# A change to a kernel

A Trainium2 kernel in raw Bass. Each change is traced through the code before it is run; then its result is given, and at the end why.

## The inputs

From the reference program:

~~~python
kernel_name = 'mk_gnn_preln_d4_gnn_r8_254a35'
~~~

The reference program's inputs, by name, type and shape:

~~~text
x: float32 [6250, 64]
src: int32 [206250]
dst: int32 [206250]
edge_attr_32: float32 [206250, 32]
L0_gnn_W: float32 [64, 64]
L0_gnn_beta: float32 [1]
L2_gnn_WM1: float32 [64, 128]
L2_gnn_bM1: float32 [128]
L2_gnn_WM2: float32 [128, 128]
L2_gnn_bM2: float32 [128]
L2_gnn_WM3: float32 [128, 64]
L2_gnn_bM3: float32 [64]
L2_gnn_WU1: float32 [128, 128]
L2_gnn_bU1: float32 [128]
L2_gnn_WU2: float32 [128, 128]
L2_gnn_bU2: float32 [128]
L2_gnn_WU3: float32 [128, 64]
L2_gnn_bU3: float32 [64]
L3_gnn_W1: float32 [96, 64]
L3_gnn_b1: float32 [64]
L3_gnn_W2: float32 [64, 64]
L3_gnn_b2: float32 [64]
L3_gnn_gamma: float32 [64]
L3_gnn_beta: float32 [64]
~~~

## The kernel

This version passes the check below. Parts that the changes do not touch are left out, as marked.

~~~python
from contextlib import ExitStack
import concourse.bass as bass
from concourse import mybir
P = 128
D = 64
EF = 32
H = 128
N = 6250
E = 206250
NT = -(-N // P)
NP = NT * P
HB = 4
NG = 4
AHEAD = 2
BT = NG * HB
# ... lines 16 to 18 left out
T = NB * BT
# ... lines 20 to 23 left out
TW = D + 2
ACC = NP + P
PAD_DST = 16384
SPAN = 32
# ... lines 28 to 43 left out
LN_EPS = 1e-5
# ... lines 45 to 49 left out
I32 = mybir.dt.int32
U32 = mybir.dt.uint32
BF16 = mybir.dt.bfloat16
F16 = mybir.dt.float16
AX_X = mybir.AxisListType.X
# ... lines 55 to 60 stand in the diff
NBK = NT // BK
assert NBK * BK == NT and NBK < 8 and BK * (D + 1) <= 512
assert 2 * SPAN < RING + 2 and RING_KEYS // 2 < 2048 - NT
def gnn_kernel(nc, x, src, dst, edge_t, beta, rows, cols, w0t, wm1, wm2, wm3, wu1, wu2, wu3, w1, w2, b2, out):
    ctx = ExitStack()
    with ctx:
        def sb(name, shape, dt=F32):
            return ctx.enter_context(nc.sbuf_tensor(name, shape, dt))
        table = nc.dram_tensor("node_table", [NP, TW], F32, kind="Internal").ap()
# ... lines 70 to 74 left out
        ident = sb("ident", [P, P])
# ... lines 76 to 82 left out
        wm1_sb = sb("wm1_sb", [D, H])
        wm2_sb = sb("wm2_sb", [H, H])
        wm3_sb = sb("wm3_sb", [H, D])
        wu1_sb = sb("wu1_sb", [D, 2, H])
        wu2_sb = sb("wu2_sb", [H, H])
        wu3_sb = sb("wu3_sb", [H, D])
        w1a_sb = sb("w1a_sb", [D, D])
# ... lines 90 to 97 left out
        score = sb("score", [P, T])
        base_row = sb("base_row", [1, (NG + LATE) * HB + T], I32)
        group_row = sb("group_row", [1, NG + LATE + T // HB], I32)
        x_sb = sb("x_sb", [P, NT, D])
        h_sb = sb("h_sb", [P, NT, TW])
        tmp = sb("tmp", [P, NT, D])
        stat = sb("stat", [P, 4, NT])
        count = sb("count", [P, NT])
        acc_all = sb("acc_all", [P, ACC])
        acc = acc_all[0:D + 1, :]
        hT = sb("hT", [D, ACC])
        ps = ctx.enter_context(nc.psum_tensor("ps", [P, 8, 512], F32))
        stages = [0]
        class Stage:
# ... lines 112 to 118 left out
            def sem(self, name):
                self.sems.append(nc.alloc_semaphore(name=self.tag + name))
                return self.sems[-1]
            def sb(self, name, shape, dt=F32):
                return self.ctx.enter_context(nc.sbuf_tensor(self.tag + name, shape, dt))
            def start(self):
                self.idle = self.sem("idle")
# ... lines 126 to 131 left out
        def linker(eng, sem):
            done = [0]
            def link(ins, n=1):
                done[0] += n
                ins.then_inc(sem, n)
                eng.wait_ge(sem, done[0])
            return link
        def on_engine(eng, engines, fast, slow):
            flag = nc.values_load(regular[0:1, 0:1], engines=engines, min_val=0, max_val=1,
                                  skip_runtime_bounds_check_because="a product of two comparisons")
            with eng.If(flag):
                fast()
            with eng.Else():
                slow()
        def load_indices():
            with Stage() as s:
                src_raw, dst_raw = s.sb("src_raw", [P, TBS, P], I32), s.sb("dst_raw", [P, TBS, P], I32)
                src_f, dst_f = s.sb("src_f", [P, TBS, P]), s.sb("dst_f", [P, TBS, P])
                first = s.sb("first", [P, T])
                below = s.sb("below", [P, T])
                threshold = s.sb("threshold", [P, 8])
                before = s.sb("before", [P, 8])
# ... lines 154 to 166 left out
                def _(sp):
                    whole = TB * P * P
                    for raw, line in ((src_raw, src), (dst_raw, dst)):
                        sp.dma_start(raw[:, 0:TB, :], line[0:whole].rearrange("(k p e) -> p k e", p=P, e=P)).then_inc(edges_in, 16)
                        sp.dma_start(raw[0:TR, TB, :], line[whole:EP].rearrange("(p e) -> p e", e=P)).then_inc(edges_in, 16)
                    for to, what in loads:
                        sp.dma_start(to, what).then_inc(weights_in, 16)
                    sp.wait_ge(counted, 1)
                    sp.dma_start(tiles_before.rearrange("(b p) -> p b", p=CP), before[0:CP, :],
                                 allow_slow_non_contiguous=True).then_inc(row_out, 16)
                    sp.wait_ge(row_out, 16)
                    sp.dma_start(row[0:1, 0, :], tiles_before.rearrange("(a n) -> a n", a=1)).then_inc(row_back, 16)
                    sp.wait_ge(row_back, 16)
                    sp.wait_ge(weights_in, 16 * len(loads))
                @block.gpsimd
                def _(pool):
                    nc.gpsimd.memset(ident[:], 0.0).then_inc(zeroed, 1)
                    numbers = dict(allow_small_or_imprecise_dtypes=True)
                    nc.gpsimd.iota(iota[:], pattern=[[1, P]], base=0, channel_multiplier=0, **numbers)
                    nc.gpsimd.iota(iota_lo[:], pattern=[[1, P]], base=0, channel_multiplier=0, **numbers)
                    nc.gpsimd.iota(iota_key[:], pattern=[[1, RING_KEYS]], base=-(RING_KEYS // 2), channel_multiplier=0, **numbers)
                    nc.gpsimd.iota(threshold[:], pattern=[[CD * CP, 8]], base=0, channel_multiplier=CD, **numbers)
                    pool.wait_ge(zeroed, 1)
                    nc.gpsimd.affine_select(out=ident[:], in_=ident[:], compare_op=ALU.not_equal, fill=1.0,
                                            base=0, pattern=[[-1, P]], channel_multiplier=1).then_inc(consts, 1)
                    pool.wait_ge(first_row, 1)
                    nc.gpsimd.partition_broadcast(first[:], dst_cols[0:1, :], P).then_inc(spread, 1)
                @block.tensor
                def _(pe):
                    pe.wait_ge(consts, 1)
                    pe.wait_ge(floats, 2)
                    n = 0
                    for raw in (src_f, dst_f):
                        for k in range(TBS):
                            rows_in = P if k < TB else TR
                            if n >= 8:
                                pe.wait_ge(copied, n - 7)
                            nc.tensor.transpose(ps[:, n % 8, 0:rows_in], raw[0:rows_in, k, :], ident[0:rows_in, 0:rows_in]).then_inc(turned, 1)
                            n += 1
                @block.vector
                def _(dve):
                    link = linker(dve, dve_link)
                    nc.vector.memset(w0_sb[:, D:D + 1], 0.0)
# ... lines 210 to 218 stand in the diff
                        nc.vector.tensor_copy(f[:, 0:TB, :], raw[:, 0:TB, :])
                        nc.vector.tensor_copy(f[0:TR, TB, :], raw[0:TR, TB, :]).then_inc(floats, 1)
                    n = 0
                    for to in (src_cols, dst_cols):
                        for k in range(TBS):
                            cols_in = P if k < TB else TR
                            dve.wait_ge(turned, n + 1)
                            nc.vector.tensor_copy(to[:, k * P:k * P + cols_in], ps[:, n % 8, 0:cols_in]).then_inc(copied, 1)
                            n += 1
                    dve.wait_ge(copied, n)
                    dve.sem_inc(first_row, 1)
# ... lines 230 to 244 left out
                    dve.sem_inc(counted, 1)
# ... lines 246 to 258 left out
                    nc.vector.tensor_scalar(verdict[:, 1:2], verdict[:, 0:1], float(CT), None, ALU.is_le)
                    link(nc.vector.tensor_scalar(verdict[:, 3:4], verdict[:, 2:3], float(SPAN), None, ALU.is_lt))
                    link(nc.vector.tensor_tensor(regular[:], verdict[:, 1:2], verdict[:, 3:4], ALU.mult))
                    def from_group():
                        grouped = lambda a: a[:].rearrange("p (q g) -> p q g", g=HB)
# ... lines 264 to 282 stand in the diff
            return slice(b * BK, (b + 1) * BK)
        def node_products(weights, width, out_ready):
            for k in range(NT):
# ... lines 286 to 312 stand in the diff
                    dve.wait_ge(norm_root, 1)
# ... lines 314 to 331 stand in the diff
                    sp.dma_start(table.rearrange("(k p) d -> p k d", p=P), h_sb[:]).then_inc(stored, 16)
                    sp.wait_ge(stored, 16)
        def window_bases(engines, i, behind, span):
            clamped = "the setup clamps every start to the number of nodes"
            def load(row, at, n):
                at = row[0:1, at:at + n] if isinstance(i, int) else row[0:1, bass.ds(at, n)]
# ... lines 338 to 346 left out
        def gather(pool, i, h, stage, got, staged, gathered, batches):
            pool.wait_ge(staged[h], i + 1)
            pool.sem_inc(batches, 1)
# ... lines 350 to 355 left out
        def stage_indices(i, h, stage, rows_free, staged):
            rows_free(i, h)
            nc.scalar.copy(stage[:, h, :], src_cols[:, i * BT + h * HB:i * BT + (h + 1) * HB] if isinstance(i, int)
                           else src_cols[:, bass.ds(i * BT + h * HB, HB)]).then_inc(staged[h], 1)
        def attention_scores():
            with Stage() as s:
# ... lines 362 to 369 left out
                staged, gathered, turned, saved, dotted, used, kept, stored = (
                    per_group(n) for n in ("staged", "gathered", "turned", "saved", "dotted", "used", "kept", "stored"))
                batches, begun, summed = s.sem("batches"), s.sem("begun"), s.sem("summed")
                keyed, hot, counted, copied, localized = (s.sem(n) for n in ("keyed", "hot", "counted", "copied", "localized"))
# ... lines 374 to 379 left out
                def _(pool):
                    with pool.Fori(0, NB) as i:
                        for h in range(NG):
                            gather(pool, i, h, stage, got, staged, gathered, batches)
# ... lines 384 to 527 left out
                def _(pe):
                    on_engine(pe, PE_ENGINE, lambda: tensor(pe, SPAN), lambda: tensor(pe, P))
                @block.vector
                def _(dve):
                    on_engine(dve, DVE_ENGINE, lambda: vector(dve, SPAN), lambda: vector(dve, P))
        def attention_weights():
            with ExitStack() as tmp_ctx, Stage() as s:
                def tb(name, shape, dt=F32):
                    return tmp_ctx.enter_context(nc.sbuf_tensor(name, shape, dt))
# ... lines 537 to 547 left out
                dst_in, turned, copied, sent, back, dve_link, pe_go, pe_done, shifted, wexp, out_sent, back2, turned2 = (
# ... lines 549 to 576 left out
                def _(sp):
                    sp.dma_start(dst_i[:], dst.rearrange("(p j) -> p j", p=P)).then_inc(dst_in, 16)
                    sp.wait_ge(copied, TBS)
                    sp.dma_start(edge_line[0:whole].rearrange("(k p e) -> p k e", p=P, e=P), lines[:, 0:TB, :]).then_inc(sent, 16)
                    sp.dma_start(edge_line[whole:EP].rearrange("(p e) -> p e", e=P), lines[0:TR, TB, :]).then_inc(sent, 16)
                    sp.wait_ge(sent, 32)
                    sp.dma_start(value, edge_line.rearrange("(p j) -> p j", p=P)).then_inc(back, 16)
                    sp.wait_ge(copied, TBS + 1)
                    for n in range(4):
                        sp.dma_start(flat[0:1, n, 1:P + 1], line[n:n + 1, :]).then_inc(row_moved, 16)
                    sp.wait_ge(wexp, 1)
                    sp.dma_start(weight_line.rearrange("(p j) -> p j", p=P), run[:]).then_inc(out_sent, 16)
                    sp.wait_ge(out_sent, 16)
                    sp.dma_start(lines[:, 0:TB, :], weight_line[0:whole].rearrange("(k p e) -> p k e", p=P, e=P)).then_inc(back2, 16)
                    sp.dma_start(lines[0:TR, TB, :], weight_line[whole:EP].rearrange("(p e) -> p e", e=P)).then_inc(back2, 16)
                    sp.wait_ge(back2, 32)
                @block.scalar
                def _(act):
                    act.wait_ge(shifted, 1)
                    nc.scalar.activation(run[:], run[:], ACT.Exp).then_inc(wexp, 1)
                @block.vector
                def _(dve):
# ... lines 599 to 644 left out
                    for k in range(TBS):
                        n_in = P if k < TB else TR
                        dve.wait_ge(turned2, k + 1)
                        nc.vector.tensor_copy(score[:, k * P:k * P + n_in], ps[:, k % 8, 0:n_in]).then_inc(copied, 1)
        def general_sums(s, kind, width):
            per_group = lambda n: [s.sem(f"{n}_{h}") for h in range(NG)]
            got, onehot = s.sb("got", [P, 1 + (kind == "kept"), NG, HB, TW]), s.sb("onehot", [P, NG, HB, P])
# ... lines 652 to 655 left out
            ready, summed = (per_group(n) for n in ("ready", "summed"))
            rows_in = per_group("rows_in")
            if kind != "kept":
                staged, batches = per_group("staged"), s.sem("batches")
            if kind == "edge":
                joined, relued, edges_in, mapped = (per_group(n) for n in ("joined", "relued", "edges_in", "mapped"))
            added, hot = s.sem("added"), s.sem("hot")
            rows_used = joined if kind == "edge" else summed
            def each_step(eng, body):
                if kind == "kept":
                    with eng.Fori(0, NB // 2) as i:
                        for m in range(2):
                            body(i * 2 + m, m, i)
                    body(NB - 1, 0, NB // 2)
                else:
                    with eng.Fori(0, NB) as i:
                        body(i, 0, i)
            def wait_rows(eng, h, m, n):
                if kind == "kept":
# ... lines 675 to 680 stand in the diff
                        for h in range(NG):
                            gather(pool, i, h, stage, got[:, 0], staged, rows_in, batches)
            def scalar(act):
                def rows_free(i, h):
                    act.wait_ge(rows_used[h], i + 1)
# ... lines 686 to 694 left out
            def sync(sp):
                if kind == "kept":
                    HALF = BT * TW // 2
                    def load(i, m, half):
                        at = i * (2 * HALF) + half * HALF
                        sp.dma_start(got[:, m, 2 * half:2 * half + 2, :, :].rearrange("p h g f -> p (h g f)"),
                                     kept_rows[:, at:at + HALF] if isinstance(i, int) else kept_rows[:, bass.ds(at, HALF)]).then_inc(rows_in[m * 2 + half], 16)
# ... lines 702 to 717 left out
            def tensor(pe, span):
# ... lines 719 to 721 left out
                def step(i, m, n):
# ... lines 723 to 743 left out
            def vector(dve, span):
                for h in range(NG - LATE, NG):
                    nc.vector.memset(ps[0:width, NG + h, :], 0.0).then_inc(summed[h], 1)
                for h in range(NG - LATE):
                    dve.sem_inc(summed[h], 1)
                if kind == "edge":
                    for h in range(NG):
                        dve.sem_inc(joined[h], 1)
                nc.vector.memset(acc[0:width, :], 0.0).then_inc(added, ZERO)
                def add_sums(bases, count, h):
                    for g in range(1 if span == SPAN else HB):
                        window = acc[0:width, bass.ds(bases[g], span)]
                        dve.wait_ge(added, count + (g + ZERO))
                        nc.vector.tensor_tensor(window, window, ps[0:width, NG + h, g * span:(g + 1) * span],
                                                ALU.add).then_inc(added, HB if span == SPAN else 1)
                def step(i, m, n):
                    bases_of = window_bases(DVE_ENGINE, i, LATE, span)
                    for h in range(NG):
# ... lines 762 to 771 stand in the diff
                                last = nc.vector.tensor_scalar(onehot[:, h, g, :], iota[:], dloc[:, bass.ds(at, 1)], score[:, bass.ds(at, 1)],
                                                               ALU.is_equal, ALU.mult)
                            last.then_inc(ready[h], 1)
                        else:
                            one_hot(onehot, h, i, span).then_inc(ready[h], 1)
                        bases = bases_of(h)
                        if kind == "edge":
                            dve.wait_ge(mapped[h], i + 2)
                            wait_rows(dve, h, m, n)
                            nc.vector.tensor_tensor(msg[:, h, :, :], got[:, m, h, :, 0:D],
                                                    ps[:, h // 2, h % 2 * HB * D:(h % 2 + 1) * HB * D].rearrange("p (g d) -> p g d", d=D),
                                                    ALU.add).then_inc(joined[h], 1)
                        dve.wait_ge(summed[h - LATE], i + (1 + (h >= LATE)))
                        add_sums(bases, i * BT + h * HB, (h - LATE) % NG)
                each_step(dve, step)
                bases_of = window_bases(DVE_ENGINE, NB, LATE, span)
# ... lines 788 to 794 stand in the diff
                if late and not first:
                    late(w - 1 if isinstance(w, int) else i * 6 + (m - 1), (m + 1) % 2)
            for m in range(6):
                one(m, m, 0, first=(m == 0))
            with eng.Fori(1, NW // 6) as i:
# ... lines 800 to 805 left out
        def window_tail(s):
            sums = s.sb("sums", [P, 2, D + 1])
            product, held, turned, put = s.sem("product"), s.sem("held"), s.sem("turned"), s.sem("put")
            def turn(w, m):
                nc.tensor.wait_ge(held, w + 3)
                nc.tensor.wait_ge(put, w + 1)
                nc.tensor.transpose(ps[0:D + 1, 2 + m, 0:WD], sums[0:WD, m, :], ident[0:WD, 0:WD]).then_inc(turned, 1)
            def put_sums(act, w, m):
                act.wait_ge(turned, w + 3)
                nc.scalar.copy(acc[:, bass.ds(w * WD, WD)], ps[0:D + 1, 2 + m, 0:WD]).then_inc(put, 1)
            return sums, product, held, turned, put, turn, put_sums
        def count_windows(s, source, rest, spare):
            WIDE = SPLIT * D + 2
            strips = s.sb("strips", [P, STRIPS - 1, WD * NT], F16)
            parts = s.sb("parts", [P, NT, WIDE], BF16)
            sums, product, held, turned, put, turn, put_sums = window_tail(s)
# ... lines 822 to 842 left out
            def scalar(act):
                for counted in (product, put, held, turned):
                    act.sem_inc(counted, 2)
                each_window(act, lambda w, m, b, n: put_sums(act, w, m))
            def vector(dve):
# ... lines 848 to 855 left out
                def window(w, m, b, n):
                    dve.wait_ge(product, w + 3)
                    dve.wait_ge(turned, w + 1)
                    nc.vector.tensor_copy(sums[0:WD, m, :], ps[0:WD, m, 2 * D:3 * D + 1]).then_inc(added_up, 1)
                    for c in (1, 0):
                        dve.wait_ge(added_up, w * 2 + (2 - c))
                        nc.vector.tensor_tensor(sums[0:WD, m, 0:D], sums[0:WD, m, 0:D], ps[0:WD, m, c * D:(c + 1) * D], ALU.add).then_inc(held if c == 0 else added_up, 1)
                each_window(dve, window)
# ... lines 864 to 870 stand in the diff
                def nothing(eng):
                    return lambda: eng.sem_inc(s.idle, 1)
# ... lines 873 to 879 stand in the diff
                def _(act):
                    if kind == "table":
                        on_engine(act, [mybir.EngineType.Activation], lambda: fast_scalar(act), lambda: scalar(act))
                    else:
                        scalar(act)
                @block.sync
                def _(sp):
                    if kind == "table":
                        on_engine(sp, [mybir.EngineType.SP], lambda: fast_sync(sp), nothing(sp))
                    else:
                        sync(sp)
                @block.tensor
                def _(pe):
                    fast = (lambda: fast_tensor(pe)) if kind == "table" else (lambda: tensor(pe, SPAN))
                    on_engine(pe, PE_ENGINE, fast, lambda: tensor(pe, P))
                @block.vector
                def _(dve):
                    fast = (lambda: fast_vector(dve)) if kind == "table" else (lambda: vector(dve, SPAN))
                    on_engine(dve, DVE_ENGINE, fast, lambda: vector(dve, P))
        def add_attention():
            with Stage() as s:
                dve_link, var_ready, root, out_ready, table_ready, stored = (
                    s.sem(n) for n in ("dve_link", "var_ready", "root", "out_ready", "table_ready", "stored"))
                block = s.start()
                @block.tensor
                def _(pe):
                    node_products(w0_sb[:], D + 1, out_ready)
                @block.vector
                def _(dve):
                    link = linker(dve, dve_link)
                    for b in range(NBK):
                        dve.wait_ge(out_ready, b + 1)
                        last = nc.vector.tensor_scalar(stat[:, 0, of_bank(b)], bank(b, D + 1)[:, :, D], 1e-30, None, ALU.max)
                    link(last)
                    link(nc.vector.reciprocal(stat[:, 1, :], stat[:, 0, :]))
                    for b in range(NBK):
                        last = nc.vector.tensor_tensor(tmp[:, of_bank(b), :], bank(b, D + 1)[:, :, 0:D],
# ... lines 917 to 943 stand in the diff
                            last = nc.tensor.matmul(ps[:, n % 2, 0:wide], w, rows_of[0:D, c:c + wide], start=(j == 0), stop=(j == len(first) - 1))
                        last.then_inc(m1, 1)
                    if 1 <= n <= len(CH):
                        k, wide = n - 1, CH[n - 1][1]
# ... lines 948 to 950 left out
                        nc.tensor.matmul(ps[:, 2 + k % 2, 0:wide], second, hid[:, 0, k % 2, 0:wide], start=True, stop=True).then_inc(m2, 1)
                    if n >= 2:
                        k, wide = n - 2, CH[n - 2][1]
                        pe.wait_ge(a2, k + 1)
                        if k >= 2:
                            pe.wait_ge(t3, k - 1)
                        for q in range(wide // P):
# ... lines 958 to 964 stand in the diff
                        if n >= 2:
                            act.wait_ge(m2, n - 1)
                        nc.scalar.activation(hid[:, 0, n % 2, 0:wide], ps[:, n % 2, 0:wide], ACT.Relu, bias=cols_sb[:, bias:bias + 1]).then_inc(a1, 1)
                    if n >= 1:
                        k, wide = n - 1, CH[n - 1][1]
                        act.wait_ge(m2, k + 1)
# ... lines 971 to 981 stand in the diff
        def message_nodes():
            with Stage() as s:
                dve_link, var_ready, root, out_ready, stored, h_ready, turned, freed, table_ready = (
# ... lines 985 to 998 stand in the diff
                    link = linker(dve, dve_link)
                    for b in range(NBK):
                        dve.wait_ge(out_ready, b + 1)
# ... lines 1002 to 1009 stand in the diff
                @block.scalar
# ... lines 1011 to 1076 stand in the diff
                @block.vector
                def _(dve):
                    link = linker(dve, dve_link)
                    link(nc.vector.tensor_scalar(stat[:, 0, :], count[:], 1.0, None, ALU.max))
                    link(nc.vector.reciprocal(stat[:, 1, :], stat[:, 0, :]))
                    for b in range(NBK):
                        dve.wait_ge(out_ready, b + 1)
# ... lines 1084 to 1087 left out
                    wide = lambda i: stat[:, i, :].unsqueeze(2).to_broadcast([P, NT, D])
                    link(nc.vector.tensor_reduce(v(0), tmp[:], AX_X, ALU.add))
                    link(nc.vector.tensor_scalar(v(0), v(0), 1.0 / D, None, ALU.mult))
                    link(nc.vector.tensor_tensor(tmp[:], tmp[:], wide(0), ALU.subtract))
                    link(nc.vector.tensor_tensor(h_sb[:, :, 0:D], tmp[:], tmp[:], ALU.mult))
                    link(nc.vector.tensor_reduce(v(1), h_sb[:, :, 0:D], AX_X, ALU.add))
                    nc.vector.tensor_scalar(v(1), v(1), 1.0 / D, LN_EPS, ALU.mult, ALU.add).then_inc(var_ready, 1)
                    dve.wait_ge(root, 1)
# ... lines 1096 to 1112 stand in the diff
        attention_weights()
        sum_edges("kept", D + 1)
        add_attention()
        sum_edges("table", D + 1, source=h_sb[:, :, 0:D], rest=tmp[:], spare=tmp[:].rearrange("p k d -> p (k d)"))
        message_nodes()
# ... lines 1118 to 1153 left out
~~~

## The check

Each version is built for the chip and then run in the instruction-level simulator with its race detector on. The run must end, and the outputs must be finite and agree with the reference within bounds. A version can fail by a data race, a semaphore race, a deadlock, NaN or inf, wrong values, a read of memory that it has not written, or a refusal by the build. The simulator fills memory that was never written with NaN and refuses most reads of bytes that still belong to an earlier tile.

## Change 1, to the kernel above

~~~diff
--- before.py
+++ after.py
@@ -55,6 +55,7 @@
 PE_ENGINE = [mybir.EngineType.PE]
 DVE_ENGINE = [mybir.EngineType.DVE]
 SP_ENGINE = [mybir.EngineType.SP]
+POOL_ENGINE = [mybir.EngineType.Pool]
 ROWS = ["bM3", "bU3", "b1", "gamma", "beta3"]
 assert EP == T * P and E <= (T - HB) * P and NC == 7 * CP and sum(GROUP_CHUNKS) == CW and 2 * NW + 1 == NB and NW % 2 == 0 and NB % 2 == 1 and NW * WD <= ACC and NT % 2
 BK = 7
@@ -210,9 +211,8 @@
                     nc.vector.memset(w0_sb[D:D + 1, 0:D], 0.0)
                     nc.vector.memset(base_row[:], 0)
                     nc.vector.memset(group_row[:], 0)
-                    nc.vector.memset(score[:], 0.0)
                     nc.vector.memset(src_cols[:, T:], 0)
-                    link(nc.vector.memset(hT[:], 0.0))
+                    link(nc.vector.memset(hT[:, NP:], 0.0))
                     nc.vector.memset(w0_sb[D:D + 1, D:D + 1], 1.0)
                     dve.wait_ge(edges_in, 64)
                     for f, raw in ((src_f, src_raw), (dst_f, dst_raw)):
@@ -264,19 +264,26 @@
                         nc.vector.tensor_tensor(grouped(dloc), grouped(dst_cols), grouped(first)[:, :, 0:1].to_broadcast([P, T // HB, HB]),
                                                 ALU.subtract).then_inc(s.idle, 1)
                     on_engine(dve, DVE_ENGINE, from_group, lambda: dve.sem_inc(s.idle, 1))
-        def norm_relu(dve, link, act_in, act_out, at):
-            v = lambda i: stat[:, i, :]
-            wide = lambda i: stat[:, i, :].unsqueeze(2).to_broadcast([P, NT, D])
-            link(nc.vector.tensor_reduce(v(0), x_sb[:], AX_X, ALU.add))
+        def center(link, k, var_ready=None):
+            v = lambda i: stat[:, i, k]
+            wide = lambda i: v(i).unsqueeze(2).to_broadcast([P, k.stop - k.start, D])
+            link(nc.vector.tensor_reduce(v(0), x_sb[:, k, :], AX_X, ALU.add))
             link(nc.vector.tensor_scalar(v(0), v(0), 1.0 / D, None, ALU.mult))
-            link(nc.vector.tensor_tensor(tmp[:], x_sb[:], wide(0), ALU.subtract))
-            link(nc.vector.tensor_tensor(h_sb[:, :, 0:D], tmp[:], tmp[:], ALU.mult))
-            link(nc.vector.tensor_reduce(v(1), h_sb[:, :, 0:D], AX_X, ALU.add))
-            nc.vector.tensor_scalar(v(1), v(1), 1.0 / D, LN_EPS, ALU.mult, ALU.add).then_inc(act_in, 1)
-            dve.wait_ge(act_out, at)
-            link(nc.vector.reciprocal(v(2), v(1)))
-            link(nc.vector.tensor_tensor(tmp[:], tmp[:], wide(2), ALU.mult))
-            link(nc.vector.tensor_scalar(h_sb[:, :, 0:D], tmp[:], 0.0, None, ALU.max))
+            link(nc.vector.tensor_tensor(tmp[:, k, :], x_sb[:, k, :], wide(0), ALU.subtract))
+            link(nc.vector.tensor_tensor(h_sb[:, k, 0:D], tmp[:, k, :], tmp[:, k, :], ALU.mult))
+            link(nc.vector.tensor_reduce(v(1), h_sb[:, k, 0:D], AX_X, ALU.add))
+            last = nc.vector.tensor_scalar(v(1), v(1), 1.0 / D, LN_EPS, ALU.mult, ALU.add)
+            if var_ready:
+                last.then_inc(var_ready, 1)
+        def scale_relu(dve, link, root, h_ready):
+            dve.wait_ge(root, 1)
+            link(nc.vector.reciprocal(stat[:, 2, :], stat[:, 1, :]))
+            for c, wide in CH:
+                k, n = slice(c // P, (c + wide) // P), wide // P
+                nc.vector.scalar_tensor_tensor(h_sb[:, k, 0:D], tmp[:, k, :], 0.0, stat[:, 2, k].unsqueeze(2).to_broadcast([P, n, D]),
+                                               ALU.max, ALU.mult).then_inc(h_ready, 1)
+        ALL = slice(0, NT)
+        CH = [(c, min(512, NP - c)) for c in range(0, NP, 512)]
         def bank(b, width):
             return ps[:, b, 0:BK * width].rearrange("p (k d) -> p k d", d=width)
         def of_bank(b):
@@ -286,27 +293,26 @@
                 last = nc.tensor.matmul(ps[:, k // BK, k % BK * width:(k % BK + 1) * width], acc[:, k * P:(k + 1) * P], weights, start=True, stop=True)
                 if k % BK == BK - 1:
                     last.then_inc(out_ready, 1)
-        def turn_nodes(pe, source, ready, turned, freed):
-            for k in range(NT):
-                if k % 4 == 0 and k >= 32:
-                    pe.wait_ge(freed, k // 4 - 7)
-                last = nc.tensor.transpose(ps[0:D, (k // 4) % 8, (k % 4) * P:(k % 4 + 1) * P], source[:, k, 0:D], ident[:])
-                if k % 4 == 3 or k == NT - 1:
-                    last.then_inc(turned, 1)
-        def save_turned(act, turned, freed):
-            for q in range(-(-NT // 4)):
-                act.wait_ge(turned, q + 1)
-                wide = min(512, NP - q * 512)
-                nc.scalar.copy(hT[:, q * 512:q * 512 + wide], ps[0:D, q % 8, 0:wide]).then_inc(freed, 1)
+        def turn_chunk(pe, source, q, bank, turned):
+            c, wide = CH[q]
+            for n in range(wide // P):
+                last = nc.tensor.transpose(ps[0:D, bank, n * P:(n + 1) * P], source[:, c // P + n, 0:D], ident[:])
+            last.then_inc(turned, 1)
+        def save_chunk(act, q, bank, turned, freed):
+            c, wide = CH[q]
+            act.wait_ge(turned, q + 1)
+            nc.scalar.copy(hT[:, c:c + wide], ps[0:D, bank, 0:wide]).then_inc(freed, 1)
         def attention_nodes():
             with Stage() as s:
-                dve_link, var_ready, root, norm_ready, norm_root, unit, turned, freed, stored, table_ready = (
-                    s.sem(n) for n in ("dve_link", "var_ready", "root", "norm_ready", "norm_root", "unit", "turned", "freed", "stored", "table_ready"))
+                dve_link, var_ready, root, h_ready, norm_ready, norm_root, unit, turned, freed, stored, table_ready = (
+                    s.sem(n) for n in ("dve_link", "var_ready", "root", "h_ready", "norm_ready", "norm_root", "unit", "turned", "freed", "stored", "table_ready"))
                 block = s.start()
                 @block.vector
                 def _(dve):
                     link = linker(dve, dve_link)
-                    norm_relu(dve, link, var_ready, root, 1)
+                    center(link, ALL, var_ready)
+                    scale_relu(dve, link, root, h_ready)
+                    dve.wait_ge(h_ready, len(CH))
                     nc.vector.memset(h_sb[:, :, D:D + 1], 1.0)
                     link(nc.vector.tensor_tensor(tmp[:], h_sb[:, :, 0:D], h_sb[:, :, 0:D], ALU.mult))
                     nc.vector.tensor_reduce(stat[:, 0, :], tmp[:], AX_X, ALU.add).then_inc(norm_ready, 1)
@@ -314,18 +320,24 @@
                     link(nc.vector.tensor_scalar(stat[:, 1, :], stat[:, 0, :], NORM_EPS, None, ALU.max))
                     link(nc.vector.reciprocal(stat[:, 2, :], stat[:, 1, :]))
                     nc.vector.tensor_copy(h_sb[:, :, D + 1], stat[:, 2, :]).then_inc(table_ready, 1)
-                    nc.vector.tensor_tensor(tmp[:], h_sb[:, :, 0:D], stat[:, 2, :].unsqueeze(2).to_broadcast([P, NT, D]), ALU.mult).then_inc(unit, 1)
+                    for c, wide in CH:
+                        k = slice(c // P, (c + wide) // P)
+                        nc.vector.tensor_tensor(tmp[:, k, :], h_sb[:, k, 0:D], stat[:, 2, k].unsqueeze(2).to_broadcast([P, wide // P, D]), ALU.mult).then_inc(unit, 1)
                 @block.scalar
                 def _(act):
                     act.wait_ge(var_ready, 1)
                     nc.scalar.activation(stat[:, 1, :], stat[:, 1, :], ACT.Sqrt).then_inc(root, 1)
                     act.wait_ge(norm_ready, 1)
                     nc.scalar.activation(stat[:, 0, :], stat[:, 0, :], ACT.Sqrt).then_inc(norm_root, 1)
-                    save_turned(act, turned, freed)
+                    for q in range(len(CH)):
+                        save_chunk(act, q, q % 8, turned, freed)
                 @block.tensor
                 def _(pe):
-                    pe.wait_ge(unit, 1)
-                    turn_nodes(pe, tmp, unit, turned, freed)
+                    for q in range(len(CH)):
+                        pe.wait_ge(unit, q + 1)
+                        if q >= 8:
+                            pe.wait_ge(freed, q - 7)
+                        turn_chunk(pe, tmp, q, q % 8, turned)
                 @block.sync
                 def _(sp):
                     sp.wait_ge(table_ready, 1)
@@ -675,6 +687,16 @@
                     eng.wait_ge(rows_in[m * 2 + h // 2], n * 16 + 16)
                 else:
                     eng.wait_ge(rows_in[h], n * (16 * HB) + 16 * HB)
+            def weigh(pool):
+                def step(i, m, n):
+                    for h in range(NG):
+                        pool.wait_ge(hot, i * NG + (h + 1))
+                        pool.sem_inc(s.idle, 1)
+                        at = i * BT + h * HB
+                        nc.gpsimd.tensor_tensor(onehot[:, h, :, 0:SPAN], onehot[:, h, :, 0:SPAN],
+                                                (score[:, at:at + HB] if isinstance(i, int) else score[:, bass.ds(at, HB)]).unsqueeze(2).to_broadcast([P, HB, SPAN]),
+                                                ALU.mult).then_inc(ready[h], 1)
+                each_step(pool, step)
             def gpsimd(pool):
                 if kind != "kept":
                     with pool.Fori(0, NB) as i:
@@ -762,10 +784,6 @@
                         dve.wait_ge(summed[h], i + 1)
                         if kind == "kept" and span == SPAN:
                             one_hot(onehot, h, i, span).then_inc(hot, 1)
-                            dve.wait_ge(hot, i * NG + (h + 1))
-                            nc.vector.tensor_tensor(onehot[:, h, :, 0:span], onehot[:, h, :, 0:span],
-                                                    score[:, bass.ds(i * BT + h * HB, HB)].unsqueeze(2).to_broadcast([P, HB, span]),
-                                                    ALU.mult).then_inc(ready[h], 1)
                         elif kind == "kept":
                             for g in range(HB):
                                 at = i * BT + (h * HB + g)
@@ -788,7 +806,7 @@
                 for h in range(LATE):
                     dve.wait_ge(summed[NG - LATE + h], NB + 1)
                     add_sums(bases_of(h), T + h * HB, NG - LATE + h)
-            return gpsimd, scalar, sync, tensor, vector
+            return gpsimd, scalar, sync, tensor, vector, weigh
         def each_window(eng, body, late=None):
             def one(w, m, i, first=False):
                 body(w, m % 2, m % STRIPS, i * 2 + m // STRIPS)
@@ -864,7 +882,7 @@
             return sync, tensor, scalar, vector
         def sum_edges(kind, width=D, source=None, rest=None, spare=None):
             with Stage() as s:
-                gpsimd, scalar, sync, tensor, vector = general_sums(s, kind, width)
+                gpsimd, scalar, sync, tensor, vector, weigh = general_sums(s, kind, width)
                 if kind == "table":
                     fast_sync, fast_tensor, fast_scalar, fast_vector = count_windows(s, source, rest, spare)
                 block = s.start()
@@ -873,7 +891,9 @@
                 @block.gpsimd
                 def _(pool):
                     if kind == "table":
-                        on_engine(pool, [mybir.EngineType.Pool], nothing(pool), lambda: gpsimd(pool))
+                        on_engine(pool, POOL_ENGINE, nothing(pool), lambda: gpsimd(pool))
+                    elif kind == "kept":
+                        on_engine(pool, POOL_ENGINE, lambda: weigh(pool), nothing(pool))
                     else:
                         gpsimd(pool)
                 @block.scalar
@@ -917,27 +937,36 @@
                                                        stat[:, 1, of_bank(b)].unsqueeze(2).to_broadcast([P, BK, D]), ALU.mult)
                     link(last)
                     link(nc.vector.tensor_tensor(x_sb[:], x_sb[:], tmp[:], ALU.add))
-                    norm_relu(dve, link, var_ready, root, 1)
-                    dve.sem_inc(table_ready, 1)
+                    center(link, ALL, var_ready)
+                    scale_relu(dve, link, root, table_ready)
                 @block.scalar
                 def _(act):
                     act.wait_ge(var_ready, 1)
                     nc.scalar.activation(stat[:, 1, :], stat[:, 1, :], ACT.Sqrt).then_inc(root, 1)
                 @block.sync
                 def _(sp):
-                    on_engine(sp, SP_ENGINE, lambda: sp.sem_inc(s.idle, 1), lambda: store_table(sp, h_sb[:], TW, table_ready, stored))
-        def store_table(sp, rows_of, width, table_ready, stored):
-            sp.wait_ge(table_ready, 1)
+                    on_engine(sp, SP_ENGINE, lambda: sp.sem_inc(s.idle, 1), lambda: store_table(sp, h_sb[:], TW, table_ready, len(CH), stored))
+        def store_table(sp, rows_of, width, table_ready, parts, stored):
+            sp.wait_ge(table_ready, parts)
             sp.dma_start(table.rearrange("(k p) d -> p k d", p=P)[:, :, 0:width], rows_of).then_inc(stored, 16)
             sp.wait_ge(stored, 16)
-        CH = [(c, min(512, NP - c)) for c in range(0, NP, 512)]
-        def mlp(s, first, last_w, last_rows, take, bias, sems, second):
+        def mlp(s, first, last_w, take, bias, sems, second, turned=None, freed=None, h_ready=None):
             m1, a1, m2, a2, m3, t3 = sems
             hid = s.sb("hid", [P, 2, 2, 512])
             def tensor(pe):
+                if turned:
+                    pe.wait_ge(h_ready, 1)
+                    turn_chunk(pe, h_sb, 0, 6, turned)
                 for n in range(len(CH) + 2):
+                    if turned and n + 1 < len(CH):
+                        if n >= 1:
+                            pe.wait_ge(freed, n)
+                        pe.wait_ge(h_ready, n + 2)
+                        turn_chunk(pe, h_sb, n + 1, 6 + (n + 1) % 2, turned)
                     if n < len(CH):
                         c, wide = CH[n]
+                        if turned:
+                            pe.wait_ge(freed, n + 1)
                         if n >= 2:
                             pe.wait_ge(a1, n - 1)
                         for j, (w, rows_of) in enumerate(first):
@@ -958,7 +987,11 @@
                             last = nc.tensor.matmul(ps[:, 4 + k % 2, q * D:(q + 1) * D], hid[:, 1, k % 2, q * P:(q + 1) * P], last_w, start=True, stop=True)
                         last.then_inc(m3, 1)
             def scalar(act):
+                if turned:
+                    save_chunk(act, 0, 6, turned, freed)
                 for n in range(len(CH) + 1):
+                    if turned and n + 1 < len(CH):
+                        save_chunk(act, n + 1, 6 + (n + 1) % 2, turned, freed)
                     if n < len(CH):
                         wide = CH[n][1]
                         act.wait_ge(m1, n + 1)
@@ -971,11 +1004,14 @@
                         if k >= 2:
                             act.wait_ge(m3, k - 1)
                         nc.scalar.activation(hid[:, 1, k % 2, 0:wide], ps[:, 2 + k % 2, 0:wide], ACT.Relu, bias=cols_sb[:, bias + 1:bias + 2]).then_inc(a2, 1)
-            def vector(dve):
+            def vector(dve, then=None):
                 for n, (c, wide) in enumerate(CH):
                     dve.wait_ge(m3, n + 1)
                     q = wide // P
                     take(c // P, q, ps[:, 4 + n % 2, 0:q * D].rearrange("p (k d) -> p k d", d=D)).then_inc(t3, 1)
+                    if then:
+                        dve.wait_ge(t3, n + 1)
+                        then(slice(c // P, c // P + q))
             return tensor, scalar, vector
         def row_of(name, q):
             return rows_sb[:, ROWS.index(name), :].unsqueeze(1).to_broadcast([P, q, D])
@@ -985,14 +1021,11 @@
                     s.sem(n) for n in ("dve_link", "var_ready", "root", "out_ready", "stored", "h_ready", "turned", "freed", "table_ready"))
                 sems = [s.sem(n) for n in ("m1", "a1", "m2", "a2", "m3", "t3")]
                 take = lambda k, q, got_ps: nc.vector.tensor_tensor(tmp[:, k:k + q, :], got_ps, row_of("bM3", q), ALU.add)
-                tensor, scalar, vector = mlp(s, [(wm1_sb[:], hT)], wm3_sb[:], None, take, 0, sems, wm2_sb[:])
+                tensor, scalar, vector = mlp(s, [(wm1_sb[:], hT)], wm3_sb[:], take, 0, sems, wm2_sb[:], turned, freed, h_ready)
                 block = s.start()
                 @block.tensor
                 def _(pe):
                     node_products(ident[0:D + 1, 0:D + 1], D + 1, out_ready)
-                    pe.wait_ge(h_ready, 1)
-                    turn_nodes(pe, h_sb, h_ready, turned, freed)
-                    pe.wait_ge(freed, -(-NT // 4))
                     tensor(pe)
                 @block.vector
                 def _(dve):
@@ -1002,8 +1035,8 @@
                         nc.vector.tensor_copy(count[:, of_bank(b)], bank(b, D + 1)[:, :, D])
                         last = nc.vector.tensor_tensor(x_sb[:, of_bank(b), :], bank(b, D + 1)[:, :, 0:D], x_sb[:, of_bank(b), :], ALU.add)
                     link(last)
-                    norm_relu(dve, link, var_ready, root, 1)
-                    dve.sem_inc(h_ready, 1)
+                    center(link, ALL, var_ready)
+                    scale_relu(dve, link, root, h_ready)
                     vector(dve)
                     dve.wait_ge(sems[5], len(CH))
                     dve.sem_inc(table_ready, 1)
@@ -1011,66 +1044,71 @@
                 def _(act):
                     act.wait_ge(var_ready, 1)
                     nc.scalar.activation(stat[:, 1, :], stat[:, 1, :], ACT.Sqrt).then_inc(root, 1)
-                    save_turned(act, turned, freed)
                     scalar(act)
                 @block.sync
                 def _(sp):
-                    on_engine(sp, SP_ENGINE, lambda: sp.sem_inc(s.idle, 1), lambda: store_table(sp, tmp[:], D, table_ready, stored))
+                    on_engine(sp, SP_ENGINE, lambda: sp.sem_inc(s.idle, 1), lambda: store_table(sp, tmp[:], D, table_ready, 1, stored))
         def update_nodes():
             with Stage() as s:
-                dve_link, var_ready, root, stored, h_ready, turned, freed, table_ready = (
-                    s.sem(n) for n in ("dve_link", "var_ready", "root", "stored", "h_ready", "turned", "freed", "table_ready"))
+                dve_link, var_ready, root, stored, h_ready, turned, freed = (
+                    s.sem(n) for n in ("dve_link", "var_ready", "root", "stored", "h_ready", "turned", "freed"))
                 mapped, taken = s.sem("mapped"), s.sem("taken")
                 biased = s.sem("biased")
                 sems = [s.sem(n) for n in ("m1", "a1", "m2", "a2", "m3", "t3")]
                 take = lambda k, q, got_ps: nc.vector.tensor_tensor(x_sb[:, k:k + q, :], got_ps, x_sb[:, k:k + q, :], ALU.add)
-                tensor, scalar, vector = mlp(s, [(wu1_sb[:, 0, :], hT), (wu1_sb[:, 1, :], acc)], wu3_sb[:], None, take, 2, sems, wu2_sb[:])
+                tensor, scalar, vector = mlp(s, [(wu1_sb[:, 0, :], hT), (wu1_sb[:, 1, :], acc)], wu3_sb[:], take, 2, sems, wu2_sb[:])
                 block = s.start()
                 @block.tensor
                 def _(pe):
                     pe.wait_ge(biased, 1)
                     tensor(pe)
-                    pe.wait_ge(h_ready, 1)
-                    turn_nodes(pe, h_sb, h_ready, turned, freed)
-                    pe.wait_ge(freed, -(-NT // 4))
-                    for k in range(NT):
-                        if k % 8 == 0 and k >= 64:
-                            pe.wait_ge(taken, k // 8 - 7)
-                        last = nc.tensor.matmul(ps[:, (k // 8) % 8, (k % 8) * D:(k % 8 + 1) * D], hT[:, k * P:(k + 1) * P], w1a_sb[:], start=True, stop=True)
-                        if k % 8 == 7 or k == NT - 1:
+                    for q in range(len(CH) + 1):
+                        if q < len(CH):
+                            if q >= 4:
+                                pe.wait_ge(freed, q - 3)
+                            pe.wait_ge(h_ready, q + 1)
+                            turn_chunk(pe, h_sb, q, q % 4, turned)
+                        if q >= 1:
+                            k, (c, wide) = q - 1, CH[q - 1]
+                            pe.wait_ge(freed, k + 1)
+                            if k >= 4:
+                                pe.wait_ge(taken, k - 3)
+                            for n in range(wide // P):
+                                last = nc.tensor.matmul(ps[:, 4 + k % 4, n * D:(n + 1) * D], hT[:, c + n * P:c + (n + 1) * P], w1a_sb[:], start=True, stop=True)
                             last.then_inc(mapped, 1)
                 @block.vector
                 def _(dve):
                     link = linker(dve, dve_link)
                     nc.vector.tensor_tensor(x_sb[:], x_sb[:], row_of("bU3", NT), ALU.add).then_inc(biased, 1)
-                    vector(dve)
-                    dve.wait_ge(sems[5], len(CH))
-                    norm_relu(dve, link, var_ready, root, 1)
-                    dve.sem_inc(h_ready, 1)
-                    for b in range(-(-NT // 8)):
-                        q = min(8, NT - 8 * b)
-                        dve.wait_ge(mapped, b + 1)
-                        last = nc.vector.tensor_tensor(tmp[:, 8 * b:8 * b + q, :], ps[:, b % 8, 0:q * D].rearrange("p (k d) -> p k d", d=D),
-                                                       row_of("b1", q), ALU.add)
-                        last.then_inc(taken, 1)
-                    dve.wait_ge(taken, -(-NT // 8))
-                    dve.sem_inc(table_ready, 1)
+                    vector(dve, then=lambda k: center(link, k))
+                    dve.sem_inc(var_ready, 1)
+                    scale_relu(dve, link, root, h_ready)
+                    for q, (c, wide) in enumerate(CH):
+                        dve.wait_ge(mapped, q + 1)
+                        k, n = c // P, wide // P
+                        nc.vector.tensor_tensor(tmp[:, k:k + n, :], ps[:, 4 + q % 4, 0:n * D].rearrange("p (k d) -> p k d", d=D),
+                                                row_of("b1", n), ALU.add).then_inc(taken, 1)
                 @block.scalar
                 def _(act):
                     scalar(act)
                     act.wait_ge(var_ready, 1)
                     nc.scalar.activation(stat[:, 1, :], stat[:, 1, :], ACT.Sqrt).then_inc(root, 1)
-                    save_turned(act, turned, freed)
+                    for q in range(len(CH)):
+                        save_chunk(act, q, q % 4, turned, freed)
                 @block.sync
                 def _(sp):
-                    sp.wait_ge(table_ready, 1)
-                    sp.dma_start(table.rearrange("(k p) d -> p k d", p=P)[:, :, 0:D], tmp[:]).then_inc(stored, 16)
-                    sp.wait_ge(stored, 16)
+                    for q, (c, wide) in enumerate(CH):
+                        sp.wait_ge(taken, q + 1)
+                        sp.dma_start(table[c:c + wide, 0:D].rearrange("(k p) d -> p k d", p=P), tmp[:, c // P:(c + wide) // P, :]).then_inc(stored, 16)
+                    sp.wait_ge(stored, 16 * len(CH))
         def finish_nodes():
             with Stage() as s:
-                dve_link, out_ready, var_ready, root, stored, done = (
-                    s.sem(n) for n in ("dve_link", "out_ready", "var_ready", "root", "stored", "done"))
+                dve_link, out_ready, var_ready, root, stored, done, shifted = (
+                    s.sem(n) for n in ("dve_link", "out_ready", "var_ready", "root", "stored", "done", "shifted"))
                 block = s.start()
+                @block.gpsimd
+                def _(pool):
+                    nc.gpsimd.tensor_tensor(x_sb[:], x_sb[:], row_of("beta3", NT), ALU.add).then_inc(shifted, 1)
                 @block.tensor
                 def _(pe):
                     node_products(w2_sb[:], D, out_ready)
@@ -1096,17 +1134,19 @@
                     link(nc.vector.reciprocal(v(2), v(1)))
                     link(nc.vector.tensor_tensor(tmp[:], tmp[:], wide(2), ALU.mult))
                     link(nc.vector.tensor_tensor(tmp[:], tmp[:], row_of("gamma", NT), ALU.mult))
-                    link(nc.vector.tensor_tensor(tmp[:], tmp[:], row_of("beta3", NT), ALU.add))
-                    nc.vector.tensor_tensor(x_sb[:], x_sb[:], tmp[:], ALU.add).then_inc(done, 1)
+                    dve.wait_ge(shifted, 1)
+                    for b in range(NBK):
+                        nc.vector.tensor_tensor(x_sb[:, of_bank(b), :], x_sb[:, of_bank(b), :], tmp[:, of_bank(b), :], ALU.add).then_inc(done, 1)
                 @block.scalar
                 def _(act):
                     act.wait_ge(var_ready, 1)
                     nc.scalar.activation(stat[:, 1, :], stat[:, 1, :], ACT.Sqrt).then_inc(root, 1)
                 @block.sync
                 def _(sp):
-                    sp.wait_ge(done, 1)
-                    sp.dma_start(out.rearrange("(k p) d -> p k d", p=P), x_sb[:]).then_inc(stored, 16)
-                    sp.wait_ge(stored, 16)
+                    for b in range(NBK):
+                        sp.wait_ge(done, b + 1)
+                        sp.dma_start(out.rearrange("(k p) d -> p k d", p=P)[:, of_bank(b), :], x_sb[:, of_bank(b), :]).then_inc(stored, 16)
+                    sp.wait_ge(stored, 16 * NBK)
         load_indices()
         attention_nodes()
         attention_scores()
~~~

### Trace

1. Hunks in order.
 - `POOL_ENGINE` is named.
 - The `score` memset goes; `hT` is zeroed only from column NP.
 - `norm_relu` becomes `center(link, k, var_ready=None)` and `scale_relu`; `CH` moves up.
 - `turn_nodes`/`save_turned` become `turn_chunk`/`save_chunk`.
 - `attention_nodes`: `unit` and `h_ready` per chunk, banks q%8.
 - `weigh` moves the one-hot product of the regular "kept" path from DVE to Pool (`hot`, `ready`, `onehot`, `score`).
 - `add_attention`: `table_ready` counts `len(CH)`.
 - `mlp`: interleaved transposes in banks 6 and 7, semaphores `turned`, `freed`, `h_ready`; `vector` gains `then`.
 - `message_nodes` uses that form.
 - `update_nodes`: `center` per chunk, transposes in banks 0-3, products in 4-7, stores per chunk.
 - `finish_nodes`: Pool adds beta3 (`shifted`), output leaves per bank group (`done`).

2. Sizes: N = 6250 gives NT = 49 and NP = 6272. `CH` has 12 chunks of 512 and one of 128 at column 6144, so 13 chunks; the last covers node tile 48. NBK = 7, of 7 tiles each.

3. Are the dropped zeros still needed? `hT` columns 0 to 6271 are filled by `save_chunk` over all 13 chunks, and the remaining 128 by the memset `hT[:, NP:]`. `score` is rewritten by `nc.vector.tensor_copy(score[:, k * P:k * P + n_in], ...)` over all T columns before the "kept" sums. Its use inside the attention-score stage is in lines left out, so nothing further can be shown there.

4. `attention_nodes`. `center(link, ALL, var_ready)` puts `var_ready` on the last tensor_scalar itself; ACT waits for 1 and takes the root. `scale_relu` waits `root`, links the reciprocal, then computes max(tmp, 0) times the reciprocal. That equals the old relu of the product, since the reciprocal of a root is positive. `dve.wait_ge(h_ready, 13)` covers the later read of `h_sb`. PE at q = 0 waits unit 1; at q = 8 it waits freed 1 for bank 0; at q = 12 freed 5 for bank 4, chunk 4. Each matches.

5. `weigh`. Is Pool allowed here? `onehot` and `score` are in SBUF, so no PSUM operand arises. DVE gives `hot` one increment per group; trip 0, h = 0 waits 1, trip i waits i*NG+h+1, last trip (NB-1)*4+4. The one-hot is rewritten only after `dve.wait_ge(summed[h], i + 1)`, and that sum follows PE's use of `ready[h]`, now given by Pool. In the general branch DVE still gives `ready`, and Pool only runs `nothing`. One branch runs, so the counts hold.

6. `mlp` with `turned`. PE turns chunk 0 into bank 6 after h_ready 1. At n = 0 it turns chunk 1 into bank 7 on h_ready 2, then waits freed 1 before the first matmul reads `hT`. At n = 1 it waits freed 1, then turns chunk 2 into bank 6, which chunk 0 had. At n = 11 it waits freed 11 and h_ready 13, and turns chunk 12 into bank 6, last used by chunk 10. ACT saves chunk 0, then n+1 before m1 n+1; PE turns n+1 before matmul n, so no cycle. Bank 6 also held node products, but DVE reads those before `h_ready` can rise. The matmul banks 0 to 5 are separate from 6 and 7.

7. `message_nodes`: does `take` overwrite `tmp` before `scale_relu` reads it? Chunk n is taken after m3 n+1, which follows h_ready n+1, given on completion of the read. Closed.

8. `update_nodes`, the statistics. `vector(dve, then=lambda k: center(link, k))` calls `center` without `var_ready`. For chunk 12, k = slice(48, 49): t3 reaches 13, then each step up to `link(nc.vector.tensor_reduce(v(1), ...))` is waited for. Then comes `last = nc.vector.tensor_scalar(v(1), v(1), 1.0 / D, LN_EPS, ...)`. With `var_ready` None, `last` gets neither `then_inc` nor link. The next line is `dve.sem_inc(var_ready, 1)`.

9. Does that increment follow the write of `stat[:, 1, 48:49]`? It is a separate instruction, not attached to `last`. The Trainium skill's PSUM page says that a sequencer instruction waits only for earlier ones to be dispatched, so an increment there is no completion signal; it must ride on the producing instruction or on a drain. No wait stands between `last` and the increment. Elsewhere the code precedes such increments by a wait, as in `dve.wait_ge(copied, n)` before `first_row`, and the removed `norm_relu` ended in a link before `sem_inc`.

10. What stands on the other side? ACT runs `act.wait_ge(var_ready, 1)` and `nc.scalar.activation(stat[:, 1, :], stat[:, 1, :], ACT.Sqrt)`, reading and writing all 49 columns, column 48 included. No other wait of ACT covers that DVE write: the last earlier ones are m2 and m3 waits, while the statistic comes after t3 13. Earlier chunks' last instructions are followed by the next chunk's waited instructions on the same in-order queue; column 48 has no such follower. So DVE's write and ACT's read and write of column 48 are unordered.

11. Remaining part of `update_nodes`. Transposes start after `h_ready`, which follows `root` and all 13 t3, so MLP banks are drained. At q = 4 freed 1 protects bank 0; k = 4 waits taken 1 for bank 4. The stores wait taken q+1, and 16*13 closes them. This part holds.

12. `finish_nodes`: Pool writes `x_sb` from the stage's start with `shifted`; DVE waits `shifted` 1 before adding, after a link on `tmp`. SP's waits done 1 to 7 match the 7 groups, and stored 112 closes the stage. Lines 1084 to 1087, the start of the DVE part, are left out.

13. Weighing. The counts, banks and Pool move close. One gap stays: `var_ready` in `update_nodes` is raised by a bare increment just after an uncompleted tensor_scalar whose output ACT takes in place. It lies on every path and no line orders it, so the race detector is expected to report DVE against ACT on `stat`. Doubt is left only for how `sem_inc` on an engine queue is treated.

Verdict before the run: it fails with a data race (chance of passing: 17 in 100).

### Result

The version failed with a data race.

~~~text
RaceCondition: Single-core race (core 0)
READ(stat) without proper synchronization with prior op WRITE(stat) which is DVE instruction #9122, but this READ is only synchronized with DVE instructions through #9121.
Prior Instruction I-9303 : DVE TensorScalarPtr wait:S[s10_dve_link]>=65 out=[dt.float32@stat_set+97:[[196, 128], [1, 1]]] in=[dt.float32@stat_set+97:[[196, 128], [1, 1]], 0.015625, 0.00001] op0=AluOpType.mult reverse0=False op1=AluOpType.add reverse1=False apply_transpose=False is_tensor_scalar_addr=False is_scalar_tensor_tensor=False is_tensor_tensor_scan=False negate_second_output=False 
Current Instruction I-9424 : ACT Activation wait:S[s10_var_ready]>=1 out=[dt.float32@stat_set+49:[[196, 128], [1, 49]]] in=[dt.float32@stat_set+49:[[196, 128], [1, 49]], 0, 1, 0] func=ActivationFunctionType.Sqrt  update:S[s10_root]++1
~~~

## Trying a fix

Step 9 found this. I-9303, DVE #9122, writes stat_set+97, which is 49 + 48: `stat[:, 1, 48:49]`. Its wait for 65 is 13 chunks times five links. I-9424 is ACT's Sqrt over 49 columns, covered only through #9121. Without `var_ready`, `center` has to link `last`.

~~~diff
--- before.py
+++ after.py
@@ -276,4 +276,6 @@
             if var_ready:
                 last.then_inc(var_ready, 1)
+            else:
+                link(last)
         def scale_relu(dve, link, root, h_ready):
             dve.wait_ge(root, 1)
~~~

Each chunk in `update_nodes` now ends with a completed wait, so `dve.sem_inc(var_ready, 1)` follows the write of column 48. `dve_link` reaches 78 before the reciprocal's link makes it 79, and `linker` keeps that count itself. The three calls with `ALL` are unchanged. No space or PSUM bank is added. The remaining risk is a later fault in the stores or in `finish_nodes`, whose middle lines are left out. Chance of passing: 88 in 100.

The patched version passed the check.

The run confirms that the link closes the race; the patched version was not run on a chip. The patch cures the fault, at a price: `else: link(last)` makes DVE wait after the closing tensor_scalar of all 13 chunks, though only the last one precedes the bare increment. Passing `var_ready` to the last `center` call instead, and dropping that increment, would add no such waits; no run tested this.

## Why change 1 failed

The deciding rule comes from the Trainium skill's PSUM page: the sequencer waits for earlier engine instructions only to be dispatched, so a separate increment does not show that they completed. On a chip it can fire before the write lands, and Sqrt may read column 48 early; the simulator's complaint is not a mere formality. Before the change, `norm_relu` was safe because the increment rode on the tensor_scalar itself, as `.then_inc(act_in, 1)`.

The trace in hindsight. The forecast was right, and steps 8 to 10 decided it. One detail is false: step 12 calls lines 1084 to 1087 the start of the DVE part, but that part's first lines, through `dve.wait_ge(out_ready, b + 1)`, are printed; the verdict does not rest on it. Step 5's claim that the sum "follows PE's use of `ready[h]`" rests on left-out PE lines, and step 12 on left-out lines inside the DVE part. The result settles the doubt in step 13 about a bare `sem_inc`: the detector does not take it as completion of the instruction before it. The trace named no second fault, and the patched version passed.

To carry over. When a helper's signal becomes optional, check each call without it: a write that another engine relies on can carry the increment itself, but if a separate `sem_inc` is to signal it, the write must be waited for or drained before that, since that increment alone does not show completion.
